# A change to a kernel

A Trainium2 kernel in raw Bass. Each change is traced through the code before it is run; then its result is given, and at the end why.

## The inputs

From the reference program:

~~~python
kernel_name = 'mk_gps_d1_gnn_r8_8de486'
~~~

The reference program's inputs, by name, type and shape:

~~~text
x: float32 [6250, 512]
src: int32 [100000]
dst: int32 [100000]
L0_gnn_self_w: float32 [512, 512]
L0_gnn_self_b: float32 [512]
L0_gnn_neigh_w: float32 [512, 512]
L0_gnn_neigh_b: float32 [512]
L0_mix_Wq: float32 [512, 512]
L0_mix_bq: float32 [512]
L0_mix_Wk: float32 [512, 512]
L0_mix_bk: float32 [512]
L0_mix_Wv: float32 [512, 512]
L0_mix_bv: float32 [512]
L0_mix_Wo: float32 [512, 512]
L0_mix_bo: float32 [512]
L0_mix_W1: float32 [512, 256]
L0_mix_b1: float32 [256]
L0_mix_W2: float32 [256, 512]
L0_mix_b2: float32 [512]
L0_mix_g1: float32 [512]
L0_mix_be1: float32 [512]
L0_mix_g2: float32 [512]
L0_mix_be2: float32 [512]
L0_ffn_Wr: float32 [512, 8]
L0_ffn_br: float32 [8]
L0_ffn_W1: float32 [8, 512, 256]
L0_ffn_b1: float32 [8, 256]
L0_ffn_W2: float32 [8, 256, 512]
L0_ffn_b2: float32 [8, 512]
~~~

## The kernel

This version passes the check below. Parts that the changes do not touch are left out, as marked.

~~~python
from contextlib import ExitStack
import concourse.bass as bass
from concourse import mybir
F32 = mybir.dt.float32
F32R = mybir.dt.float32r
I32 = mybir.dt.int32
U32 = mybir.dt.uint32
ALU = mybir.AluOpType
ACT = mybir.ActivationFunctionType
AX = mybir.AxisListType
P = 128
EPS_LN = 1e-5
EPS_FLOW = 1e-6
class Flow:
    def __init__(self, sem, n=1, ahead=2):
        self.sem, self.n, self.credit = sem, n, ahead * n
    def after(self, t, k=None):
# ... lines 18 to 28 left out
def give_credit(eng, flows):
    for f in flows:
        for sem in (f.sems if isinstance(f, Transfers) else [f.sem]):
            if f.credit:
                eng.sem_inc(sem, f.credit)
def stages(eng, tiles, *parts, first=0, period=2, peel=0):
    low, high = min(a for a, _ in parts), max(a for a, _ in parts)
    def turn(t, phase):
        for ahead, step in parts:
            if not isinstance(t, int) or first <= t + ahead < tiles:
                step(t + ahead, (phase + ahead) % period)
    start = first - low + peel
    looped = max(0, (tiles - 1 - high - start) // period * period)
    for t in range(first - high, start):
        turn(t, t % period)
    if looped:
        with eng.Fori(start, start + looped - period + 1, period) as i:
            for q in range(period):
                turn(i + q if q else i, (start + q) % period)
    for t in range(start + looped, tiles - low):
        turn(t, t % period)
def gps_layer_kernel(nc, x, src, dst, self_wT, self_b, neigh_wT, neigh_b, Wq, bq, Wk, bk, Wv, bv, Wo, bo,
                     W1, b1, W2, b2, g1, be1, g2, be2, Wr, br, E1, e1b, E2, e2b, out):
    N, D = x.shape
# ... lines 53 to 56 left out
    C = D // P
    H = 8
    DH = D // H
    HID = W1.shape[1]
    HC = HID // P
    EXPERTS = E1.shape[0]
# ... lines 63 to 68 left out
    HT = (N + EXPERTS * (P - 1)) // P
# ... lines 70 to 80 left out
    def tile_rows(d, t, rows=P):
        return d[bass.ds(t * P, rows), :]
    def dram(name, shape, dt=F32):
        return nc.dram_tensor(name, shape, dt, kind="Internal").ap()
# ... lines 85 to 96 left out
    def sem(name):
        live.append(nc.alloc_semaphore(name=name))
        return live[-1]
# ... lines 100 to 109 left out
    class Scope:
        def __init__(self):
            self.stack = ExitStack()
        def sb(self, name, shape, dt=F32):
            return self.stack.enter_context(nc.sbuf_tensor(name, shape, dt))
        def ps(self, name, shape, dt=F32):
            return self.stack.enter_context(nc.psum_tensor(name, shape, dt))
        def two(self, name, shape, dt=F32):
            return [self.sb(f"{name}{s}", shape, dt) for s in range(2)]
        def close(self):
            self.stack.close()
# ... lines 121 to 129 left out
    def row_statistics(e, stats, mean, var, tmp, made):
        m0, m1 = stats[:, :, 1], stats[:, :, 4]
        e.tensor_tensor(mean[:, :], m0, m1, ALU.add).then_inc(made, 1)
        e.tensor_tensor(tmp[:, :], m0, m1, ALU.subtract).then_inc(made, 1)
# ... lines 134 to 143 left out
    def scatter_step(e, dest, places, recs, rows, columns, to, rec, first, scat, f_slot):
        def scatter(t, s):
# ... lines 146 to 148 left out
            e.tensor_copy(to[s][0:rows, 0:columns], places[0:rows, column]).then_inc(f_slot.sem, 1)
# ... lines 150 to 153 left out
            for j in range(columns):
                e.indirect_dma_start(dest, bass.IndirectOffsetOnAxis(to[s][0:rows, j:j + 1], 0),
                                     rec[s][0:rows, 2 * j:2 * j + 2], None).then_inc(scat.sems[s], 16)
        return scatter
    def scatter_records(e, dest, places, recs, rows, columns, to, rec, first, turns, scat, f_slot):
# ... lines 159 to 161 left out
        if turns > 2:
            stages(e, turns, (0, scatter), first=2)
        for t in range(max(0, turns - 2), turns):
            e.wait_ge(scat.sems[t % 2], scat.after(t, t % 2))
    with top:
# ... lines 167 to 174 stand in the diff
        assert FUSED * STEPS < ETILES // GRP
        assert SCAT_E * SCAT_LAST == SCAT * (SCAT_TURNS - SCAT_A - SCAT_B - SCAT_C)
        assert SCAT * SCAT_TURNS == EJ
        ident = G.sb("ident", [P, P])
        ones = G.sb("ones", [P, P])
# ... lines 180 to 183 left out
        both = G.sb("both", [P, TILES, 2 * EXPERTS])
        br_rows = G.sb("br_rows", [P, EXPERTS])
        expert_of_tile = G.sb("expert_of_tile", [1, ST], I32)
        Till = Scope()
        bucket_of_tile = Till.sb("bucket_of_tile", [1, RT], I32)
        b2_rows = Till.sb("b2_rows", [P, D])
        wr_pair = Till.sb("wr_pair", [P, C, 2, EXPERTS], F32R)
        Held = Scope()
# ... lines 192 to 197 stand in the diff
        place_i = Held.sb("place_i", [P, EJ], I32)
        records = Held.sb("records", [P, EJ, 2], I32)
        to8 = Held.two("to8", [P, SCAT], I32)
        rec8 = Held.two("rec8", [P, 2 * SCAT], I32)
        M = Scope()
# ... lines 203 to 223 left out
        S = Scope()
# ... lines 225 to 305 left out
        with nc.Block() as block:
# ... lines 307 to 335 left out
            def _(e):
# ... lines 337 to 339 left out
                e.memset(ones[:, :], 1.0).then_inc(s_cons, 1)
# ... lines 341 to 358 left out
                e.memset(qsum[:, :], 0.0).then_inc(s_cons, 1)
                e.memset(ksum[:, :], 0.0).then_inc(s_cons, 1)
# ... lines 361 to 368 left out
            def _(e):
# ... lines 370 to 380 left out
                e.matmul(ps_e[0:TILES, 128:129], in_tiles, ones[:, 0:1], start=True, stop=True).then_inc(s_emm, 1)
# ... lines 382 to 421 left out
            def _(e):
# ... lines 423 to 490 left out
                e.tensor_tensor(ends[:, :], ends[:, :], padded[:, :], ALU.subtract).then_inc(s_count, 1)
# ... lines 492 to 495 left out
                for b in range(LOOKED):
# ... lines 497 to 501 left out
                    if b < TILES:
                        rows = rows_of(b)
                        if g == 0:
                            e.wait_ge(xs_in.sems[t % 2], xs_in.after(t, t % 2))
                        e.bn_stats(stats[0:rows, b, :], xs[t % 2][0:rows, g, :]).then_inc(f_xs.sem, 1)
# ... lines 507 to 546 left out
                for i, n in enumerate(names):
                    for c in range(C):
                        e.wait_ge(s_hi, C * i + c + 1)
                        e.scalar_tensor_tensor(out=wlo[n][:, c, :], in0=raw[i][:, c, :],
                                               scalar=gcol[:, c:c + 1] if folded[n] else 1.0,
                                               in1=whi[n][:, c, :].bitcast(F32), op0=ALU.mult,
                                               op1=ALU.subtract).then_inc(s_lo, 1)
# ... lines 554 to 559 left out
        B = Scope()
# ... lines 561 to 568 left out
        V = B.two("V", [P, D])
# ... lines 570 to 588 left out
        with nc.Block() as block:
            @block.sync
            def _(e):
                give_credit(e, flows)
                def front(t, s):
                    rows = rows_of(t)
                    e.wait_ge(f_xn.sem, f_xn.freed(t))
                    e.dma_start(X[s][0:rows, :], tile_rows(x, t, rows)).then_inc(x_in.sems[s], 16)
# ... lines 597 to 608 left out
            def _(e):
                def front(t, s):
# ... lines 611 to 613 left out
                    e.tensor_scalar(XN[s][:, :], X[s][:, :], mean_all[:, bass.ds(t, 1)],
                                    rs_all[:, bass.ds(t, 1)], ALU.subtract, ALU.mult).then_inc(f_xn.sem, 1)
# ... lines 616 to 632 left out
                def sums(t, s):
                    rows = rows_of(t)
                    e.wait_ge(f_acc.sem, f_acc.after(t - 1))
                    e.wait_ge(f_made["q"].sem, f_made["q"].after(t))
                    e.tensor_tensor(qsum[0:rows, :], qsum[0:rows, :], Q[s][0:rows, :], ALU.add)\
                        .then_inc(f_acc.sem, 1)
                    e.wait_ge(f_made["k"].sem, f_made["k"].after(t))
                    e.tensor_tensor(ksum[0:rows, :], ksum[0:rows, :], K[s][0:rows, :], ALU.add)\
                        .then_inc(f_acc.sem, 1)
# ... lines 642 to 661 left out
            def _(e):
                def front(t, s):
                    e.wait_ge(f_pt.sem, f_pt.after(t))
                    e.wait_ge(f_prod.sem, f_prod.freed(t))
                    e.activation(XH[s][:, :, :], PT[s][:, :, :], ACT.Copy).then_inc(f_hi.sem, 1)
# ... lines 667 to 676 left out
        Cs = Scope()
        G7 = 7
        turns7 = TILES // G7
        assert turns7 * G7 == TILES
        Q = Cs.two("Qc", [P, G7, D])
        K = Cs.two("Kc", [P, G7, D])
# ... lines 683 to 693 stand in the diff
        e_sum = Cs.sb("e_sum", [P, H])
        head_mask = Cs.sb("head_mask", [H, D])
        picked = QA[0:H, 0:2, :]
        wo_raw = K[turns7 % 2]
        XN = Cs.two("XNc", [P, D])
        XH = Cs.two("XHc", [P, C, P], F32R)
# ... lines 700 to 718 stand in the diff
        s_sums = sem("s_sums")
        s_kvn = sem("s_kvn")
        s_esum = sem("s_esum")
# ... lines 722 to 726 left out
        q_in, k_in = transfers("q_in"), transfers("k_in")
        f_sum = flow("f_sum", 6)
        f_use = flow("f_use")
        q_in3, k_in3, v_in3 = transfers("q_in3"), transfers("k_in3"), transfers("v_in3")
        f_dot = flow("f_dot", 5)
# ... lines 732 to 743 left out
        with nc.Block() as block:
            @block.sync
            def _(e):
# ... lines 747 to 749 left out
                def load_sums(t, s):
                    e.wait_ge(f_use.sem, f_use.freed(t))
                    e.dma_start(Q[s][:, :, :], turn_rows_of(q_d, t)).then_inc(q_in.sems[s], 16)
                    e.dma_start(K[s][:, :, :], turn_rows_of(k_d, t)).then_inc(k_in.sems[s], 16)
                load_sums(0, 0)
                load_sums(1, 1)
                stages(e, turns7, (0, load_sums), first=2)
                def load_mix(t, s):
                    e.wait_ge(f_kv.sem, f_kv.freed(t))
                    e.dma_start(K[s][:, :, :], turn_rows_of(k_d, t)).then_inc(k_in3.sems[s], 16)
                    e.dma_start(Q[s][:, :, :], turn_rows_of(q_d, t)).then_inc(q_in3.sems[s], 16)
                    e.dma_start(V[s][:, :, :], turn_rows_of(v_d, t)).then_inc(v_in3.sems[s], 16)
# ... lines 762 to 767 stand in the diff
                e.dma_start(wo_raw[:, 0:C, :], Wo.rearrange("(c p) n -> p c n", p=P)).then_inc(s_wo, 16)
# ... lines 769 to 774 stand in the diff
                e.memset(head_mask[:, :], 1.0).then_inc(s_mask, 1)
                e.wait_ge(s_mask, 2)
# ... lines 777 to 783 left out
            def _(e):
                e.matmul(PQ[:, :], ones[:, :], qsum[:, :], start=True, stop=True).then_inc(s_rowmm, 1)
                e.matmul(PK[:, :], ones[:, :], ksum[:, :], start=True, stop=True).then_inc(s_rowmm, 1)
# ... lines 787 to 797 left out
                def tile_products(t, s, i, second):
                    u, b = side_tile(t, s, i, second)
                    turn_tile(u + 1, 1 - b)
                    e.wait_ge(f_lo.sem, f_lo.after(u))
                    e.wait_ge(f_y.sem, f_y.after(u - 1))
# ... lines 803 to 810 stand in the diff
                        last = isinstance(t, int) and t == turns7 - 1 and g == G7 - 1
                        e.matmul(PSI[0:H, :], inv[s][0:rows, g, 0:H], Q[s][0:rows, g, :], start=False, stop=last)
                        mm = e.matmul(PSO[0:H, :], inv[s][0:rows, g, H:2 * H], K[s][0:rows, g, :], start=False,
                                      stop=last)
                    mm.then_inc(f_use.sem, 1)
# ... lines 816 to 823 stand in the diff
                         stop=False)
                def kv(t, s):
# ... lines 826 to 828 left out
                    for g in range(G7):
                        rows = rows_in(t, g)
# ... lines 831 to 841 left out
                e.matmul(PSI[:, 0:H], ones[:, :], e_sum[:, :], start=True, stop=True).then_inc(s_rowmm, 1)
# ... lines 843 to 852 left out
            def _(e):
                def exps(t, s):
                    e.wait_ge(f_dot.sem, f_dot.after(t))
                    e.activation(ex[s][:, :, 0:H], dots[s][:, :, 0:H], ACT.Exp, scale=-1.0).then_inc(f_exp.sem, 1)
                    e.activation(ex[s][:, :, H:2 * H], dots[s][:, :, H:2 * H], ACT.Exp).then_inc(f_exp.sem, 1)
                def high_tile(u, b):
                    if not_last(u):
                        e.wait_ge(f_pt.sem, f_pt.after(u))
                        e.wait_ge(f_sp.sem, f_sp.freed(u))
                        e.activation(XH[b][:, :, :], PT[:, :, :], ACT.Copy).then_inc(f_hi.sem, 1)
# ... lines 863 to 870 left out
                def tile_out(t, s, i, second):
# ... lines 872 to 877 left out
                    e.activation(YO[b][:, :], PN[:, :], ACT.Copy).then_inc(f_y.sem, 1)
# ... lines 879 to 883 left out
                def sides2(t, s):
                    for i in range(SIDE2):
# ... lines 886 to 894 stand in the diff
                for c in range(C):
                    e.wait_ge(s_wmm, c + 1)
                    e.activation(wmix_hi[:, c, :], PW[c % 2][:, :], ACT.Copy).then_inc(s_whi, 1)
# ... lines 898 to 905 stand in the diff
                def low_tile(u, b):
                    if not_last(u):
                        e.wait_ge(f_hi.sem, f_hi.after(u))
                        e.tensor_tensor(XL[b][:, :, :], PT[:, :, :], XH[b][:, :, :].bitcast(F32), ALU.subtract)\
# ... lines 910 to 916 left out
                def dot(t, s, ins, f, row_of_q, row_of_k, between):
                    e.wait_ge(f.sem, f.after(t - 1))
                    for i, (b, row) in enumerate(((Q, row_of_q), (K, row_of_k))):
                        e.wait_ge(ins[i].sems[s], ins[i].after(t, s))
                        if i:
                            e.wait_ge(f.sem, f.after(t, 2))
                        e.scalar_tensor_tensor(out=QA[:, :, :], in0=b[s][:, :, :], scalar=EPS_FLOW,
                                               in1=row[:, :].unsqueeze(1).broadcast_to([P, G7, D]),
                                               op0=ALU.add, op1=ALU.mult).then_inc(f.sem, 1)
                        between(2 * i)
                        e.wait_ge(f.sem, f.after(t, 2 * i + 1))
                        e.tensor_reduce(dots[s][:, :, i * H:(i + 1) * H], heads(QA), AX.X, ALU.add)\
                            .then_inc(f.sem, 1)
                        between(2 * i + 1)
                    e.wait_ge(f.sem, f.after(t, 4))
# ... lines 932 to 938 stand in the diff
                    e.tensor_copy(scale_all[:, bass.ds(G7 * t, G7), :], inv[s][:, :, 0:H]).then_inc(f_sum.sem, 1)
                def sums_turn(t, s):
                    def between(i):
                        if i < SIDE1:
                            tile_self(t, s, i, False)
                    if isinstance(t, int) and t == turns7 - 1:
                        for i in range(SIDE1):
                            tile_self(t, s, i, False)
# ... lines 947 to 965 stand in the diff
                    return a.unsqueeze(3).broadcast_to([P, G7, H, DH])
                def mix(t, s):
                    e.wait_ge(f_exp.sem, f_exp.after(t))
                    e.tensor_scalar(alloc[:, :, :], ex[s][:, :, 0:H], 1.0, None, ALU.add).then_inc(f_mul.sem, 1)
# ... lines 970 to 977 left out
                    if isinstance(t, int) and t == turns7 - 1:
                        e.tensor_tensor(e_acc[:, 0:G7 - 1, :], e_acc[:, 0:G7 - 1, :], ex[s][:, 0:G7 - 1, H:2 * H],
                                        ALU.add)
                        e.tensor_tensor(e_acc[0:TAIL, G7 - 1, :], e_acc[0:TAIL, G7 - 1, :],
                                        ex[s][0:TAIL, G7 - 1, H:2 * H], ALU.add).then_inc(f_mul.sem, 1)
# ... lines 983 to 985 left out
                def mix_turn(t, s):
                    def between(i):
# ... lines 988 to 996 left out
                e.wait_ge(f_mul.sem, f_mul.after(turns7 - 1))
# ... lines 998 to 1000 left out
                e.reciprocal(e_inv[:, :], PSI[:, 0:H]).then_inc(s_kvn, 1)
# ... lines 1002 to 1004 left out
                e.wait_ge(f_kv.sem, f_kv.after(turns7 - 1))
                for c in range(C):
                    for h in range(P // DH):
                        r = slice(h * DH, (h + 1) * DH)
                        ins = e.scalar_tensor_tensor(out=kv_blocks[r, c, :], in0=PKV[r, c, :],
                                                     scalar=e_inv[r, c * (P // DH) + h:c * (P // DH) + h + 1],
                                                     in1=block_mask[r, :], op0=ALU.mult, op1=ALU.mult)
                    ins.then_inc(s_kvn, 1)
                for c in range(C):
                    e.wait_ge(s_whi, c + 1)
                    e.tensor_tensor(wmix_lo[:, c, :], PW[c % 2][:, :], wmix_hi[:, c, :].bitcast(F32),
                                    ALU.subtract).then_inc(s_wlo, 1)
        Cs.close()
        Wn.close()
        clear_semaphores()
        R = Scope()
        agg = R.sb("agg", [P, TILES * D])
        Wm = Scope()
        w1_hi = Wm.sb("w1_hi", [P, C, HID], F32R)
# ... lines 1024 to 1043 stand in the diff
        UH = Es.two("UH", [P, C, P], F32R)
        UL = Es.two("UL", [P, C, P], F32R)
        HB = Es.sb("HB", [P, HID])
        HG = Es.two("HG", [P, HID])
        HH = Es.sb("HH", [P, HC, P], F32R)
        HL = Es.sb("HL", [P, HC, P], F32R)
        X = Es.two("Xe", [P, D])
        XN = Es.two("XNe", [P, D])
        Y = Es.two("Ye", [P, D])
# ... lines 1053 to 1058 stand in the diff
        sc = Es.two("sc_e", [P, 1])
        PTQ = Es.ps("PTQ", [P, C, P])
        PTU = Es.ps("PTU", [P, C, P])
        PO = Es.ps("PO", [P, D])
# ... lines 1063 to 1079 stand in the diff
        xm_out = transfers("xm_out", period=XMS)
        f_qs = flow("f_qs")
        f_tq = flow("f_tq")
# ... lines 1083 to 1101 left out
        f_sum = flow("f_sum4")
        f_xm = flow("f_xm")
        flows = [f_slot, scat, x_in, xn_in, qs_in, xm_out, f_qs, f_tq, f_qh, f_ql, f_po, f_xnb, f_y, f_st, f_mv, f_dev, f_rs,
                 f_tu, f_uh, f_ul, f_ph, f_hb, f_hg, f_th, f_hh, f_hl, f_pf, f_sum, f_xm]
        AGG_FIRST, AGG_SIZE, AGG_LOADS = 3, 7, 2
        AGG_REST = TILES - AGG_FIRST * AGG_SIZE
        assert AGG_REST % AGG_LOADS == 0 and AGG_REST // AGG_LOADS < FRONT
        def by_two(step):
            return lambda t, s: step(t, s % 2)
        with nc.Block() as block:
# ... lines 1112 to 1126 stand in the diff
                def load_x(t, s):
                    rows = rows_of(t)
                    e.wait_ge(f_sum.sem, f_sum.freed(t))
                    e.dma_start(X[s][0:rows, :], tile_rows(x, t, rows)).then_inc(x_in.sems[s], 16)
# ... lines 1131 to 1141 left out
            def _(e):
                scatter = scatter_step(e, rec_d, place_i, records, P, SCAT_E, to8, rec8,
                                       SCAT * (SCAT_A + SCAT_B + SCAT_C), scat, f_slot)
                stages(e, SCAT_LAST, (0, scatter))
                for s in range(2):
# ... lines 1147 to 1166 stand in the diff
                    for c in range(C):
                        mm = e.transpose(PTU[:, c, :], Y[s][:, c * P:(c + 1) * P], ident[:, :])
                    mm.then_inc(f_tu.sem, 1)
                def attention(t, s):
                    e.wait_ge(f_ql.sem, f_ql.after(t))
                    e.wait_ge(f_y.sem, f_y.after(t - 1))
                    split_products(e, PO[:, :], QH[s], QL[s], wmix_hi, wmix_lo, C).then_inc(f_po.sem, 1)
# ... lines 1174 to 1179 stand in the diff
                    e.wait_ge(f_ql.sem, f_ql.after(t - 1))
                    for c in range(C):
                        mm = e.transpose(PTQ[:, c, :], QS[s][:, c * P:(c + 1) * P], ident[:, :])
                    mm.then_inc(f_tq.sem, 1)
# ... lines 1184 to 1189 stand in the diff
                    e.wait_ge(f_hl.sem, f_hl.after(t - 1))
                    for m in range(HC):
                        mm = e.transpose(PHT[:, m, :], HG[s][:, m * P:(m + 1) * P], ident[:, :])
                    mm.then_inc(f_th.sem, 1)
                stages(e, FRONT, (1, turn_y), (2, attention), (1, first_products), (3, turn_q),
# ... lines 1195 to 1212 stand in the diff
                    e.activation(UH[s][:, :, :], PTU[:, :, :], ACT.Copy).then_inc(f_uh.sem, 1)
                def gelu(t, s):
# ... lines 1215 to 1217 left out
                def high_q(t, s):
                    e.wait_ge(f_tq.sem, f_tq.after(t))
                    e.wait_ge(f_po.sem, f_po.freed(t))
                    e.activation(QH[s][:, :, :], PTQ[:, :, :], ACT.Copy).then_inc(f_qh.sem, 1)
                def high_hidden(t, s):
                    e.wait_ge(f_th.sem, f_th.after(t))
                    e.wait_ge(f_pf.sem, f_pf.after(t - 1))
                    e.activation(HH[:, :, :], PHT[:, 0:HC, :], ACT.Copy).then_inc(f_hh.sem, 1)
# ... lines 1226 to 1229 left out
                def load_agg(t, s):
                    if not (isinstance(t, int) and t >= AGG_REST // AGG_LOADS):
                        for i in range(AGG_LOADS):
                            u = AGG_FIRST * AGG_SIZE + AGG_LOADS * t + i
                            e.dma_start(agg[:, bass.ds(u * D, D)], tile_rows(self_d, u)).then_inc(s_agg, 16)
# ... lines 1235 to 1262 stand in the diff
                        .then_inc(f_low.sem, 1)
                def low_u(t, s):
# ... lines 1265 to 1269 left out
                def scaled_q(t, s):
                    e.wait_ge(qs_in.sems[s], qs_in.after(t, s))
                    rows = QS[s][:, :].rearrange("p (h d) -> p h d", h=H)
                    e.tensor_tensor(rows, rows, scale_all[:, bass.ds(t, 1), :].rearrange("p t h -> p (t h)")
                                    .unsqueeze(2).broadcast_to([P, H, DH]), ALU.mult).then_inc(f_qs.sem, 1)
                def xn_with_bias(t, s):
                    e.wait_ge(xn_in.sems[s], xn_in.after(t, s))
                    e.tensor_tensor(XN[s][:, :], XN[s][:, :], bo_rows[:, :], ALU.add).then_inc(f_xnb.sem, 1)
                def y_statistics(t, s):
                    e.wait_ge(f_po.sem, f_po.after(t))
                    e.wait_ge(f_xnb.sem, f_xnb.after(t))
                    e.wait_ge(f_sum.sem, f_sum.freed(t))
                    e.wait_ge(f_tu.sem, f_tu.freed(t))
                    e.wait_ge(f_dev.sem, f_dev.freed(t))
                    e.tensor_tensor(Y[s][:, :], PO[:, :], XN[s][:, :], ALU.add).then_inc(f_y.sem, 1)
# ... lines 1285 to 1298 left out
                def sum_up(t, s):
                    e.wait_ge(x_in.sems[s % 2], x_in.after(t, s % 2))
                    e.wait_ge(xm_out.sems[s], xm_out.freed(t, s))
                    e.tensor_tensor(XM[s][:, :], X[s % 2][:, :], Y[s % 2][:, :], ALU.add).then_inc(f_sum.sem, 1)
                def mixed(t, s):
                    e.wait_ge(f_pf.sem, f_pf.after(t))
                    e.wait_ge(f_sum.sem, f_sum.after(t))
                    e.tensor_tensor(XM[s][:, :], PF[:, :], XM[s][:, :], ALU.add).then_inc(f_xm.sem, 1)
# ... lines 1307 to 1327 left out
        QS = place_i[:, 0:D].bitcast(F32)
# ... lines 1329 to 1349 left out
        f_pf, f_sum, f_xm = flow("f_pf5"), flow("f_sum5"), flow("f_xm5")
# ... lines 1351 to 1357 left out
        with nc.Block() as block:
            @block.sync
            def _(e):
# ... lines 1361 to 1367 left out
                def load_x(m, rows=P):
                    e.dma_start(X[0:rows, :], tile_rows(x, m + FRONT, rows)).then_inc(x_in.sems[0], 16)
# ... lines 1370 to 1372 left out
                def tile(m, rows=P):
# ... lines 1374 to 1377 left out
                    e.wait_ge(f_sum.sem, f_sum.after(m))
# ... lines 1379 to 1401 left out
            def _(e):
# ... lines 1403 to 1425 left out
                def first_products(m):
                    e.wait_ge(f_ul.sem, f_ul.after(m))
                    split_products(e, PM[:, 0:HID], AH, AL, w1_hi, w1_lo, C).then_inc(f_ph.sem, 1)
# ... lines 1429 to 1433 left out
                def second_products(m):
                    e.wait_ge(f_hl.sem, f_hl.after(m))
                    split_products(e, PM[:, :], HH, HL, w2_hi, w2_lo, HC).then_inc(f_pf.sem, 1)
# ... lines 1437 to 1445 left out
            def _(e):
                def tile(m):
                    e.wait_ge(f_tq.sem, f_tq.after(m))
                    e.wait_ge(f_ph.sem, f_ph.after(m - 1))
                    e.activation(AH[:, :, :], PMT[:, :, :], ACT.Copy).then_inc(f_qh.sem, 1)
                    e.wait_ge(f_tu.sem, f_tu.after(m))
                    e.wait_ge(f_po.sem, f_po.after(m))
                    e.activation(AH[:, :, :], PMT[:, :, :], ACT.Copy).then_inc(f_uh.sem, 1)
# ... lines 1454 to 1460 left out
                    e.activation(HH[:, :, :], PMT[:, 0:HC, :], ACT.Copy).then_inc(f_hh.sem, 1)
                woven(e, tile)
            @block.vector
            def _(e):
# ... lines 1465 to 1481 left out
                def add(t, j, b):
                    rows = agg[:, bass.ds(b * D, D)]
                    e.wait_ge(f_add.sem, f_add.after(t, j) if j else f_add.after(t - 1))
                    e.wait_ge(f_emm.sem, f_emm.after(t, j + 1))
                    e.tensor_tensor(rows, rows, PA[j][:, :], ALU.add).then_inc(f_add.sem, 1)
                def scaled_q(m):
                    e.wait_ge(qs_in.sems[0], qs_in.after(m, 0))
                    rows = QS.rearrange("p (h d) -> p h d", h=H)
                    e.tensor_tensor(rows, rows, scale_all[:, bass.ds(m + FRONT, 1), :].rearrange("p t h -> p (t h)")
                                    .unsqueeze(2).broadcast_to([P, H, DH]), ALU.mult).then_inc(f_qs.sem, 1)
                def xn_with_bias(m):
                    e.wait_ge(xn_in.sems[0], xn_in.after(m, 0))
                    e.tensor_tensor(XN, XN, bo_rows[:, :], ALU.add).then_inc(f_xnb.sem, 1)
# ... lines 1495 to 1568 left out
        Es = Scope()
# ... lines 1570 to 1596 left out
        with nc.Block() as block:
# ... lines 1598 to 1661 left out
            def _(e):
                def x1_of(t, s):
                    rows = agg[:, bass.ds(t * D, D)]
# ... lines 1665 to 1667 left out
                def x1_statistics(t, s):
                    rows = agg[:, bass.ds(t * D, D)]
# ... lines 1670 to 1705 left out
        ONCE = 7
        BATCHES = 2 * TILES // ONCE
# ... lines 1708 to 1716 left out
        RAWS = 4
# ... lines 1718 to 1778 left out
        with nc.Block() as block:
# ... lines 1780 to 1821 left out
            def _(e):
# ... lines 1823 to 1841 left out
                for b in range(BATCHES):
                    e.wait_ge(s_vals, 2 * b + 2)
                    half, first = 2 * b // BATCHES, 2 * b % BATCHES == 0
# ... lines 1845 to 1872 left out
            def _(e):
# ... lines 1874 to 1939 left out
                for b in range(BATCHES):
                    s, half, t0 = b % 2, 2 * b // BATCHES, ONCE * b % TILES
# ... lines 1942 to 1973 left out
        ROUND = 8
# ... lines 1975 to 1983 left out
        PH = [F3.ps(f"PHm{s}", [P, D]) for s in range(2)]
        PHT = [F3.ps(f"PHTm{s}", [P, C, P]) for s in range(2)]
# ... lines 1986 to 2013 left out
        with nc.Block() as block:
# ... lines 2015 to 2021 left out
            def _(e):
# ... lines 2023 to 2054 left out
                stages(e, ST, (AHEAD, gather_from(zx2_d)), (-1, scatter_to(out, slice(D, 2 * D))),
                       first=HT, period=ROUND)
                all_out(ST)
            @block.tensor
            def _(e):
# ... lines 2060 to 2094 left out
                for first, after in ((0, HT), (HT, ST)):
                    stages(e, after, (0, first_products), (2, turn_rows), (-1, second_products), (0, turn_hidden),
                           first=first, period=ROUND, peel=ROUND - 1)
# ... lines 2098 to 2115 left out
            def _(e):
# ... lines 2117 to 2147 left out
                for first, after in ((0, HT), (HT, ST)):
                    stages(e, after, (0, bias), (2, low_rows), (0, sum_rows), (-1, outputs), (0, low_hidden),
                           first=first, period=ROUND, peel=ROUND - 1)
# ... lines 2151 to 2177 left out
~~~

## The check

Each version is built for the chip and then run in the instruction-level simulator with its race detector on. The run must end, and the outputs must be finite and agree with the reference within bounds. A version can fail by a data race, a semaphore race, a deadlock, NaN or inf, wrong values, a read of memory that it has not written, or a refusal by the build. The simulator fills memory that was never written with NaN and refuses most reads of bytes that still belong to an earlier tile. The race detector takes semaphore waits and drains, with what follows from them, as order. Queue order serves between TensorE's matmuls and transposes, except in the row-tile case below; on another engine it does not order a compute instruction's write after an earlier compute instruction's read, whatever the distance. It also counts as data races, when nothing orders them, two engines on one PSUM bank and 32-partition quadrant, reads included; two matmuls from different row tiles of one tiling mode into one bank and quadrant; and two Pool instructions in which different Q7 cores both read or both write the same 16 partitions, the cores being counted from each operand's start partition. A wait on an engine's compute instruction covers its earlier compute instructions. Most reads of SBUF or PSUM bytes last written under another tensor's name are refused, padding included.

## Change 1, to the kernel above

~~~diff
--- before.py
+++ after.py
@@ -167,8 +167,8 @@
         G = Scope()
         SCAT = 17
         SCAT_TURNS = EJ // SCAT
-        SCAT_A, SCAT_B, SCAT_C = 2, 18, 19
-        SCAT_E, SCAT_LAST = 7, 17
+        SCAT_A, SCAT_B, SCAT_C = 2, 18, 22
+        SCAT_E, SCAT_LAST = 4, 17
         FUSED = 34
         FRONT = TILES - FUSED
         STEPS = 4
@@ -192,6 +192,7 @@
         qsum = Held.sb("qsum", [P, D])
         ksum = Held.sb("ksum", [P, D])
         block_mask = Held.sb("block_mask", [P, P])
+        b1_rows = Held.sb("b1_rows", [P, HID])
         rs_all = Held.sb("rs_all", [P, TILES])
         mean_all = Held.sb("mean_all", [P, TILES])
         r2_all = Held.sb("r2_all", [P, TILES])
@@ -683,11 +684,8 @@
         V = Cs.two("Vc", [P, G7, D])
         QA = Cs.sb("QA", [P, G7, D])
         KA = QA
-        q_row = Cs.sb("q_row", [P, D])
-        k_row = Cs.sb("k_row", [P, D])
         dots = Cs.two("dots", [P, G7, 2 * H])
         inv = Cs.two("inv", [P, G7, 2 * H])
-        ex = Cs.two("ex", [P, G7, 2 * H])
         alloc = Cs.sb("alloc", [P, G7, H])
         alloc_inv = Cs.sb("alloc_inv", [P, G7, H])
         e_acc = Cs.sb("e_acc", [P, G7, H])
@@ -700,19 +698,39 @@
         XL = Cs.two("XLc", [P, C, P], F32R)
         YO = Cs.two("YOc", [P, D])
         SO = Cs.two("SOc", [P, D])
+        w1_mid = [half[:, i * HID:(i + 1) * HID] for half in (qsum, ksum) for i in range(C // 2)]
+        assert C * HID == 2 * D and D == 2 * HID
+        raw1 = V[0][:, 0:2, :].rearrange("p a (b n) -> p (a b) n", n=HID)
+        be2_wide = V[0][:, 2, :].rearrange("p (c m) -> p c m", c=C)
+        wr_raw = V[0][:, 3, 0:C * EXPERTS].rearrange("p (c n) -> p c n", c=C)
+        b1raw = V[0][0:1, 4, 0:HID]
+        g2col, be2col = V[0][:, 5, 0:C], V[0][:, 5, C:2 * C]
         kv_blocks = QA[:, 2, :].rearrange("p (c m) -> p c m", c=C)
         e_inv = Cs.sb("e_inv", [P, H])
         PQ = Cs.ps("PQ", [P, D])
         PK = Cs.ps("PK", [P, D])
         PSI = Cs.ps("PSI", [P, D])
         PSO = Cs.ps("PSO", [P, D])
+        EXW = G7 * 2 * H
+        ex = [PSO[:, s * EXW:(s + 1) * EXW].rearrange("p (g m) -> p g m", g=G7) for s in range(2)]
         PKV = Cs.ps("PKV", [P, C, P])
         PW = [Cs.ps(f"PW{s}", [P, D]) for s in range(2)]
         PT = Cs.ps("PTc", [P, C, P])
+        front_bank = PKV[:, :, :].rearrange("p c m -> p (c m)")
+        column_sums, bias_sums = front_bank[:, 0:HID], front_bank[:, HID:2 * HID]
         PN, PS = PW
         SIDE1, SIDE2 = 3, 4
         assert (SIDE1 + SIDE2) * turns7 == TILES
         s_wo = sem("s_wo")
+        s_raw_f = sem("s_raw_f")
+        s_rows_f = sem("s_rows_f")
+        s_wide_f = sem("s_wide_f")
+        s_scaled_f = sem("s_scaled_f")
+        s_bsum_f = sem("s_bsum_f")
+        s_mid_f = sem("s_mid_f")
+        s_router_hi = sem("s_router_hi")
+        s_router_lo = sem("s_router_lo")
+        RAWS = 5
         s_mask = sem("s_mask")
         s_row = sem("s_row")
         s_rowmm = sem("s_rowmm")
@@ -762,6 +780,9 @@
                 e.wait_ge(f_use.sem, f_use.after(turns7 - 2))
                 load_mix(1, 1)
                 e.wait_ge(f_use.sem, f_use.after(turns7 - 1))
+                e.wait_ge(s_bsum_f, 1)
+                e.wait_ge(s_scaled_f, C)
+                e.wait_ge(s_router_lo, 1)
                 load_mix(0, 0)
                 stages(e, turns7, (0, load_mix), first=2)
                 e.wait_ge(f_kv.sem, f_kv.after(turns7 - 2))
@@ -769,6 +790,7 @@
                 for f in (y_out, self_out):
                     for s in range(2):
                         e.wait_ge(f.sems[s], f.after(TILES - 1 - s, (TILES - 1 - s) % 2))
+                e.wait_ge(s_rows_f, 16 * 2)
             @block.gpsimd
             def _(e):
                 e.memset(e_acc[:, :, :], 0.0).then_inc(s_mask, 1)
@@ -803,8 +825,19 @@
                     split_products(e, PN[:, :], XH[b], XL[b], whi["neigh"], wlo["neigh"], C).then_inc(f_np.sem, 1)
                     e.wait_ge(f_so.sem, f_so.after(u - 1))
                     split_products(e, PS[:, :], XH[b], XL[b], whi["self"], wlo["self"], C).then_inc(f_sp.sem, 1)
+                def front_weights():
+                    e.wait_ge(s_scaled_f, C)
+                    for c in range(C):
+                        e.matmul(column_sums, ones[:, :], w1_mid[c], start=(c == 0), stop=(c == C - 1))
+                    e.wait_ge(s_wide_f, C)
+                    e.matmul(bias_sums, ones[0:1, :], b1raw, start=True, stop=False)
+                    for c in range(C):
+                        mm = e.matmul(bias_sums, be2_wide[:, c, :], raw1[:, c, :], start=False, stop=(c == C - 1))
+                    mm.then_inc(s_bsum_f, 1)
                 def sums(t, s):
                     tile_products(t, s, 0, False)
+                    if isinstance(t, int) and t == 0:
+                        front_weights()
                     e.wait_ge(f_sum.sem, f_sum.after(t, 5))
                     for g in range(G7):
                         rows = rows_in(t, g)
@@ -816,8 +849,10 @@
                     for i in range(1, SIDE1):
                         tile_products(t, s, i, False)
                 turn_tile(0, 0)
-                stages(e, turns7, (0, sums))
+                sums(0, 0)
+                stages(e, turns7, (0, sums), first=1)
                 e.wait_ge(s_sums, 2)
+                e.wait_ge(s_mid_f, C + 1)
                 e.matmul(PQ[:, :], ones[0:H, :], picked[:, 0, :], start=True, stop=True).then_inc(s_rowmm, 1)
                 e.matmul(PK[:, :], ones[0:H, :], picked[:, 1, :], start=True, stop=True).then_inc(s_rowmm, 1)
                 e.matmul(PKV[:, :, :].rearrange("p c m -> p (c m)"), zeros[:, 0:P], zeros[:, :], start=True,
@@ -886,9 +921,19 @@
                         tile_out(t, s, i, True)
                 for u in range(2):
                     load_xn(u, u)
+                e.dma_start(raw1, W1.rearrange("(c p) n -> p c n", p=P)).then_inc(s_raw_f, 16)
+                e.dma_start(g2col, g2).then_inc(s_raw_f, 16)
+                e.dma_start(be2col, be2).then_inc(s_raw_f, 16)
+                e.dma_start(wr_raw, Wr.rearrange("(c p) n -> p c n", p=P)).then_inc(s_raw_f, 16)
+                e.dma_start(b1raw, b1.rearrange("(a n) -> a n", a=1)).then_inc(s_raw_f, 16)
                 high_tile(0, 0)
                 load_xn(2, 0)
+                for rows, b in ((b2_rows, b2), (br_rows, br)):
+                    e.dma_start(rows[:, :], b.rearrange("(a n) -> a n", a=1).broadcast_to(list(rows.shape)))\
+                        .then_inc(s_rows_f, 16)
                 sides1(0, 0)
+                e.wait_ge(s_raw_f, 16 * RAWS)
+                e.activation(wr_pair[:, :, 0, :], wr_raw, ACT.Copy).then_inc(s_router_hi, 1)
                 stages(e, turns7, (0, sides1), first=1)
                 stages(e, turns7, (0, sides2), (1, exps))
                 store_self(TILES - 1, (TILES - 1) % 2)
@@ -898,8 +943,8 @@
             @block.vector
             def _(e):
                 e.wait_ge(s_rowmm, 2)
-                e.tensor_scalar(q_row[:, :], PQ[:, :], EPS_FLOW, None, ALU.add).then_inc(s_row, 1)
-                e.tensor_scalar(k_row[:, :], PK[:, :], EPS_FLOW, None, ALU.add).then_inc(s_row, 1)
+                e.tensor_scalar(PQ[:, :], PQ[:, :], EPS_FLOW, None, ALU.add).then_inc(s_row, 1)
+                e.tensor_scalar(PK[:, :], PK[:, :], EPS_FLOW, None, ALU.add).then_inc(s_row, 1)
                 e.wait_ge(s_row, 2)
                 def heads(a):
                     return a[:, :, :].rearrange("p g (h d) -> p g h d", h=H)
@@ -932,7 +977,7 @@
                 def no_side(i):
                     pass
                 def sums(t, s, between):
-                    dot(t, s, (q_in, k_in), f_sum, k_row, q_row, between)
+                    dot(t, s, (q_in, k_in), f_sum, PK, PQ, between)
                     e.wait_ge(f_use.sem, f_use.freed(t))
                     e.reciprocal(inv[s][:, :, :], dots[s][:, :, :]).then_inc(f_sum.sem, 1)
                     e.wait_ge(f_sum.sem, f_sum.after(t, 5))
@@ -947,19 +992,33 @@
                     else:
                         sums(t + 1, 1 - s, between)
                 low_tile(0, 0)
+                e.wait_ge(s_raw_f, 16 * RAWS)
+                for c in range(C):
+                    e.tensor_scalar(w1_mid[c], raw1[:, c, :], g2col[:, c:c + 1], None, ALU.mult).then_inc(s_scaled_f, 1)
+                for c in range(C):
+                    e.tensor_scalar(be2_wide[:, c, :], ones[:, :], be2col[:, c:c + 1], None, ALU.mult)\
+                        .then_inc(s_wide_f, 1)
                 sums(0, 0, no_side)
+                e.wait_ge(s_bsum_f, 1)
+                for c in range(C):
+                    e.scalar_tensor_tensor(out=w1_mid[c], in0=column_sums, scalar=-1.0 / D, in1=w1_mid[c],
+                                           op0=ALU.mult, op1=ALU.add).then_inc(s_mid_f, 1)
+                e.tensor_copy(b1_rows[:, :], bias_sums).then_inc(s_mid_f, 1)
                 stages(e, turns7, (0, sums_turn))
+                e.wait_ge(s_router_hi, 1)
+                e.tensor_tensor(wr_pair[:, :, 1, :], wr_raw, wr_pair[:, :, 0, :].bitcast(F32), ALU.subtract)\
+                    .then_inc(s_router_lo, 1)
                 e.wait_ge(f_use.sem, f_use.after(turns7 - 1))
                 e.wait_ge(s_mask, 4)
                 e.tensor_tensor(picked[:, 0, :], PSI[0:H, :], head_mask[:, :], ALU.mult).then_inc(s_sums, 1)
                 e.tensor_tensor(picked[:, 1, :], PSO[0:H, :], head_mask[:, :], ALU.mult).then_inc(s_sums, 1)
                 e.wait_ge(s_rowmm, 4)
-                e.tensor_scalar(q_row[:, :], PQ[:, :], EPS_FLOW, None, ALU.add).then_inc(s_row, 1)
-                e.tensor_scalar(k_row[:, :], PK[:, :], EPS_FLOW, None, ALU.add).then_inc(s_row, 1)
+                e.tensor_scalar(PQ[:, :], PQ[:, :], EPS_FLOW, None, ALU.add).then_inc(s_row, 1)
+                e.tensor_scalar(PK[:, :], PK[:, :], EPS_FLOW, None, ALU.add).then_inc(s_row, 1)
                 e.wait_ge(s_row, 4)
                 def dots3(t, s, between):
                     e.wait_ge(f_exp.sem, f_exp.freed(t))
-                    dot(t, s, (q_in3, k_in3), f_dot, k_row, q_row, between)
+                    dot(t, s, (q_in3, k_in3), f_dot, PK, PQ, between)
                     e.tensor_scalar(dots[s][:, :, H:2 * H], dots[s][:, :, H:2 * H], -1.0, 1.0, ALU.max, ALU.min)\
                         .then_inc(f_dot.sem, 1)
                 def wide(a):
@@ -1024,20 +1083,7 @@
         w1_lo = Wm.sb("w1_lo", [P, C, HID], F32R)
         w2_hi = Wm.sb("w2_hi", [P, HC, D], F32R)
         w2_lo = Wm.sb("w2_lo", [P, HC, D], F32R)
-        b1_rows = Wm.sb("b1_rows", [P, HID])
         bo_rows = Wm.sb("bo_rows", [P, D])
-        Once = Scope()
-        raw1 = Once.sb("w1_raw", [P, C, HID])
-        raw2 = Once.sb("w2_raw", [P, HC, D])
-        w1_mid = Once.sb("w1_mid", [P, C, HID])
-        g2col = Once.sb("g2col", [P, C])
-        be2col = Once.sb("be2col", [P, C])
-        be2_wide = Once.sb("be2_wide", [P, C, P])
-        wr_raw = Once.sb("wr_raw", [P, C, EXPERTS])
-        br_raw = Once.sb("br_raw", [1, EXPERTS])
-        b1raw = Once.sb("b1raw", [1, HID])
-        brow2 = Once.sb("brow2", [1, 2, D])
-        Once.close()
         Es = Scope()
         QH = Es.two("QH", [P, C, P], F32R)
         QL = Es.two("QL", [P, C, P], F32R)
@@ -1053,6 +1099,7 @@
         XMS = 4
         XM = [*Es.two("XMe", [P, D]), qsum, ksum]
         QS = Es.two("QSe", [P, D])
+        raw2 = Es.sb("w2_raw", [P, HC, D])
         stats = Es.two("stats_e", [P, 6])
         mv = Es.two("mv_e", [P, 2])
         rs = Es.two("rs_e", [P, 1])
@@ -1063,17 +1110,11 @@
         PH = Es.ps("PH", [P, D])
         PHT = Es.ps("PHT", [P, C, P])
         PF = Es.ps("PF", [P, D])
-        PR = Es.ps("PR", [P, D])
         s_in4 = sem("s_in4")
         s_agg = sem("s_agg")
-        s_wide4 = sem("s_wide4")
-        s_mm4 = sem("s_mm4")
         s_hi4 = sem("s_hi4")
-        s_v4 = sem("s_v4")
-        s_scaled = sem("s_scaled")
-        s_mean4 = sem("s_mean4")
-        s_mid4 = sem("s_mid4")
-        column_sums = PHT[:, :, :].rearrange("p c n -> p (c n)")[:, 0:HID]
+        s_lo4 = sem("s_lo4")
+        s_rows4 = sem("s_rows4")
         f_slot = flow("f_slot_e", 2)
         scat = transfers("scat_e", SCAT_E, credit=0)
         x_in, xn_in, qs_in = transfers("x_in4"), transfers("xn_in4"), transfers("qs_in4")
@@ -1112,15 +1153,8 @@
             @block.sync
             def _(e):
                 give_credit(e, flows)
-                e.dma_start(raw1[:, :, :], W1.rearrange("(c p) n -> p c n", p=P)).then_inc(s_in4, 16)
                 e.dma_start(raw2[:, :, :], W2.rearrange("(c p) n -> p c n", p=P)).then_inc(s_in4, 16)
-                e.dma_start(wr_raw[:, :, :], Wr.rearrange("(c p) n -> p c n", p=P)).then_inc(s_in4, 16)
-                e.dma_start(br_raw[:, :], br.rearrange("(a n) -> a n", a=1)).then_inc(s_in4, 16)
-                e.dma_start(g2col[:, :], g2).then_inc(s_in4, 16)
-                e.dma_start(be2col[:, :], be2).then_inc(s_in4, 16)
-                e.dma_start(b1raw[:, :], b1.rearrange("(a n) -> a n", a=1)).then_inc(s_in4, 16)
-                e.dma_start(brow2[:, 0, :], bo.rearrange("(a n) -> a n", a=1)).then_inc(s_in4, 16)
-                e.dma_start(brow2[:, 1, :], b2.rearrange("(a n) -> a n", a=1)).then_inc(s_in4, 16)
+                e.dma_start(bo_rows[:, :], bo.rearrange("(a n) -> a n", a=1).broadcast_to([P, D])).then_inc(s_rows4, 16)
                 def load_qs(t, s):
                     e.wait_ge(f_tq.sem, f_tq.freed(t))
                     e.dma_start(QS[s][:, :], tile_rows(q_d, t)).then_inc(qs_in.sems[s], 16)
@@ -1147,20 +1181,6 @@
                     e.wait_ge(scat.sems[s], scat.after(SCAT_LAST - 1 - s, (SCAT_LAST - 1 - s) % 2))
             @block.tensor
             def _(e):
-                e.wait_ge(s_in4, 16 * 9)
-                e.matmul(PO[:, :], ones[0:1, :], brow2[:, 0, :], start=True, stop=True)
-                e.matmul(PF[:, :], ones[0:1, :], brow2[:, 1, :], start=True, stop=True)
-                e.matmul(PR[:, 0:EXPERTS], ones[0:1, :], br_raw[:, :], start=True, stop=True)
-                e.wait_ge(s_wide4, C)
-                e.matmul(PH[:, 0:HID], ones[0:1, :], b1raw[:, :], start=True, stop=False)
-                for c in range(C):
-                    mm = e.matmul(PH[:, 0:HID], be2_wide[:, c, :], raw1[:, c, :], start=False, stop=(c == C - 1))
-                mm.then_inc(s_mm4, 1)
-                e.wait_ge(s_scaled, C)
-                for c in range(C):
-                    mm = e.matmul(column_sums, ones[:, :], w1_mid[:, c, :], start=(c == 0), stop=(c == C - 1))
-                mm.then_inc(s_mean4, 1)
-                e.wait_ge(s_v4, 4)
                 def turn_y(t, s):
                     e.wait_ge(f_y.sem, f_y.after(t))
                     e.wait_ge(f_ul.sem, f_ul.after(t - 1))
@@ -1174,6 +1194,7 @@
                 def first_products(t, s):
                     e.wait_ge(f_ul.sem, f_ul.after(t))
                     e.wait_ge(f_hb.sem, f_hb.after(t - 1))
+                    e.wait_ge(s_lo4, 1)
                     split_products(e, PH[:, 0:HID], UH[s], UL[s], w1_hi, w1_lo, C).then_inc(f_ph.sem, 1)
                 def turn_q(t, s):
                     e.wait_ge(f_qs.sem, f_qs.after(t))
@@ -1184,6 +1205,7 @@
                 def second_products(t, s):
                     e.wait_ge(f_hl.sem, f_hl.after(t))
                     e.wait_ge(f_xm.sem, f_xm.after(t - 1))
+                    e.wait_ge(s_lo4, 2)
                     split_products(e, PF[:, :], HH, HL, w2_hi, w2_lo, HC).then_inc(f_pf.sem, 1)
                 def turn_hidden(t, s):
                     e.wait_ge(f_hg.sem, f_hg.after(t))
@@ -1195,18 +1217,16 @@
                        (0, second_products), (1, turn_hidden))
             @block.scalar
             def _(e):
+                for c in range(C):
+                    e.activation(w1_hi[:, c, :], w1_mid[c], ACT.Copy).then_inc(s_hi4, 1)
+                e.wait_ge(s_in4, 16)
+                for c in range(HC):
+                    e.activation(w2_hi[:, c, :], raw2[:, c, :], ACT.Copy).then_inc(s_hi4, 1)
                 for i in range(AGG_FIRST):
                     n = AGG_SIZE
                     e.dma_start(agg[:, i * n * D:(i + 1) * n * D].rearrange("p (t d) -> p t d", d=D),
                                 self_d[i * n * P:(i + 1) * n * P, :].rearrange("(t p) d -> p t d", p=P))\
                         .then_inc(s_agg, 16)
-                e.wait_ge(s_in4, 16 * 9)
-                e.activation(wr_pair[:, :, 0, :], wr_raw[:, :, :], ACT.Copy).then_inc(s_hi4, 1)
-                for c in range(HC):
-                    e.activation(w2_hi[:, c, :], raw2[:, c, :], ACT.Copy).then_inc(s_hi4, 1)
-                for c in range(C):
-                    e.wait_ge(s_mid4, c + 1)
-                    e.activation(w1_hi[:, c, :], w1_mid[:, c, :], ACT.Copy).then_inc(s_hi4, 1)
                 def high_u(t, s):
                     e.wait_ge(f_tu.sem, f_tu.after(t))
                     e.wait_ge(f_ph.sem, f_ph.freed(t))
@@ -1235,28 +1255,14 @@
                 stages(e, FRONT, (1, high_u), (1, deviation), (2, load_agg), (1, gelu), (3, high_q), (1, high_hidden))
             @block.vector
             def _(e):
-                e.wait_ge(s_in4, 16 * 9)
                 for c in range(C):
-                    e.tensor_scalar(be2_wide[:, c, :], ones[:, :], be2col[:, c:c + 1], None, ALU.mult)\
-                        .then_inc(s_wide4, 1)
-                for c in range(C):
-                    e.tensor_scalar(w1_mid[:, c, :], raw1[:, c, :], g2col[:, c:c + 1], None, ALU.mult)\
-                        .then_inc(s_scaled, 1)
-                e.wait_ge(s_mean4, 1)
-                for c in range(C):
-                    e.scalar_tensor_tensor(out=w1_mid[:, c, :], in0=column_sums, scalar=-1.0 / D,
-                                           in1=w1_mid[:, c, :], op0=ALU.mult, op1=ALU.add).then_inc(s_mid4, 1)
-                e.wait_ge(s_hi4, 1 + HC)
-                e.tensor_tensor(w2_lo[:, :, :], raw2[:, :, :], w2_hi[:, :, :].bitcast(F32), ALU.subtract)
-                e.wait_ge(s_hi4, C + 1 + HC)
-                e.tensor_tensor(w1_lo[:, :, :], w1_mid[:, :, :], w1_hi[:, :, :].bitcast(F32), ALU.subtract)
-                e.wait_ge(s_mm4, 1)
-                e.tensor_tensor(wr_pair[:, :, 1, :], wr_raw[:, :, :], wr_pair[:, :, 0, :].bitcast(F32), ALU.subtract)
-                e.tensor_copy(b1_rows[:, :], PH[:, 0:HID]).then_inc(s_v4, 1)
-                e.tensor_copy(br_rows[:, :], PR[:, 0:EXPERTS]).then_inc(s_v4, 1)
-                e.tensor_copy(bo_rows[:, :], PO[:, :]).then_inc(s_v4, 1)
-                e.tensor_copy(b2_rows[:, :], PF[:, :]).then_inc(s_v4, 1)
-                e.wait_ge(s_v4, 4)
+                    e.wait_ge(s_hi4, c + 1)
+                    ins = e.tensor_tensor(w1_lo[:, c, :], w1_mid[c], w1_hi[:, c, :].bitcast(F32), ALU.subtract)
+                ins.then_inc(s_lo4, 1)
+                e.wait_ge(s_hi4, C + HC)
+                e.tensor_tensor(w2_lo[:, :, :], raw2[:, :, :], w2_hi[:, :, :].bitcast(F32), ALU.subtract)\
+                    .then_inc(s_lo4, 1)
+                e.wait_ge(s_rows4, 16)
                 def low(to, bank, hi, f_high, f_low, t):
                     e.wait_ge(f_high.sem, f_high.after(t))
                     e.tensor_tensor(to[:, :, :], bank, hi[:, :, :].bitcast(F32), ALU.subtract)\
~~~

### Trace

1. Hunks in order.
- SCAT_C becomes 22 and SCAT_E 4.
- b1_rows moves to Held.
- q_row, k_row and the SBUF ex go.
- w1_mid becomes views of qsum and ksum. The raws become views of V[0].
- ex becomes two views of PSO. column_sums and bias_sums become halves of PKV. New semaphores and RAWS = 5 appear.
- Sync gets waits before load_mix(0, 0) and on s_rows_f.
- PE gets front_weights, a peeled sums(0, 0) and a wait on s_mid_f.
- ACT gets five raw loads, two row loads and the router copy.
- DVE adds EPS_FLOW in place in PQ and PK, scales W1, makes be2_wide, centres w1_mid, and makes b1_rows and the router low part.
- The fourth block loses Once, PR and the old preparation. It gains raw2 in Es, s_lo4 and s_rows4.

2. Scatter counts. The assert is `SCAT_E * SCAT_LAST == SCAT * (SCAT_TURNS - SCAT_A - SCAT_B - SCAT_C)`. The old form 7 * 17 = 17 * (T - 39) gives T = 46. The new one gives 4 * 17 = 68 and 17 * (46 - 42) = 68. It holds. The Pool start offset uses the same sum.

3. Do the V[0] views fit, and who fills them? C = 4, D = 512, HID = 256. raw1 takes rows 0 and 1 of V[0], be2_wide row 2, wr_raw row 3, b1raw row 4 and the columns row 5, all below G7 = 7. ACT issues exactly five loads on s_raw_f, and ACT and DVE both wait for 16 * RAWS = 80, the full count. be2_wide is written by DVE and PE waits `s_wide_f, C`. RAWS = 4 is assigned only after this block has closed.

4. Is V[0] refilled too early? load_mix(0, 0) waits for s_bsum_f (PE reads of raw1, be2_wide and b1raw), for s_scaled_f 4 and for s_router_lo 1. The last is the DVE subtraction, which itself waited for the ACT router copy. load_mix(1, 1) touches V[1] only. These three waits cover every reader.

5. Is w1_mid over qsum safe? PE reads qsum and ksum in the row matmuls that raise s_rowmm. DVE begins with `e.wait_ge(s_rowmm, 2)` and writes w1_mid later, so the write after read is ordered. The in-place centring follows s_bsum_f, whose matmul comes after the column matmuls on PE.

6. Can front_weights hang? On DVE the order is low_tile(0, 0), raw wait, four scalings, four widenings, sums(0), wait s_bsum_f. On PE it is tile_products(0), front_weights, then f_sum.after(0, 5). PE needs only s_scaled_f and s_wide_f, raised before DVE waits for PE. ACT issues its loads before high_tile(0, 0). Its router copy comes after sides1(0, 0), and DVE needs that copy only after every sums turn. No cycle appears.

7. PKV bank. The column group finishes at c = 3, then the bias group starts in the other half. A start clears bits of the whole bank but no data, as the Trainium skill's PSUM page says, and the column group is complete, so its sums stay. DVE reads both halves after s_bsum_f. PE reuses PKV after `e.wait_ge(s_mid_f, C + 1)`, that is 5: four centrings and the b1 copy. Closed.

8. Peeled PE loop. TILES is 49 and turns7 = 7: with first=1 start is 1, looped is (7 - 1 - 0 - 1) // 2 * 2 = 4, so t = 1..4 loop and 5, 6 are unrolled. Slot 1 goes with t = 1, and the last t remains an int, so `last` is still seen.

9. PQ and PK as rows. `scalar_tensor_tensor` reads Q or K from SBUF and one PSUM row operand, so only one tensor input is from PSUM. The next PE write to PQ waits s_sums 2, after all DVE reads. The in-place add writes fp32. Legal and ordered.

10. Fourth block. ACT reads w1_mid and raises s_hi4; DVE waits c + 1 for each piece. w2_lo waits 4 + 2 = 6. XM[2] is qsum: does sum_up(2) overwrite w1_mid under its readers? Y(2) needs f_po.after(2). PE runs attention(2) in turn 0, after first_products(0) in turn -1, which waited s_lo4 1. The chain covers the DVE reads, and s_hi4 covers those of ACT. bo_rows waits for s_rows4 16.

11. Space. Es gains 4 KiB for raw2, Held gains 1 KiB, and Wm loses 1 KiB. The total cannot be formed.

12. ex in PSO. EXW = 7 * 16 = 112, so ex[0] is columns 0..111 and ex[1] columns 112..223 of one 2 KiB bank, on all 128 partitions. ACT writes `ex[s]` after only `f_dot.after(t)`. DVE reads in mix(t) after only `f_exp.after(t)`. The old SBUF slots kept exps(t+1) off the bytes that mix(t) reads. PSO's earlier PE writes and the picked read are over by dots3(0), so the question is only ACT against DVE.

13. By hand. DVE finishes dots3(0) and f_dot reaches after(0); ACT writes ex[0]. If DVE then does dots3(1) before mix(0), its clamp raises f_dot to after(1), ACT begins exps(1) into columns 112..223, and DVE enters mix(0), reading columns 0..111 for the alloc add and the e_acc sum. f_exp.after(0) was met earlier, so nothing holds either. The same bank and quadrants meet, which the PSUM page counts as a collision whatever the columns. If mix(0) comes before dots3(1), f_dot.after(1) covers the reads and all is ordered.

14. Which order is it? The body of mix_turn is left out. Printed signs: ACT runs `(0, sides2), (1, exps)`, one turn ahead; ex and dots have two slots; dots3 waits `f_exp.freed(t)`, two turns back. With mix first, one slot would have served and the DVE would stall behind sides2 each turn. These signs favour dots3(t+1) before mix(t), without proving it. In that order turns 0, 1 and every middle turn collide; only the last, with no next exps, is clean.

15. Weighing. The new V[0], qsum and PKV uses are each closed by a wait. The two ex slots in one PSO bank have no printed wait that keeps exps(t+1) from mix(t)'s reads, and the double slots suggest that overlap. The forecast is a PSUM bank conflict between ACT and DVE. A pass remains possible if the unseen mix_turn puts mix first; space is a lesser doubt.

Verdict before the run: it fails with a data race (chance of passing: 45 in 100).

### Result

The version passed the check. It also gave the right result on a Trainium2 chip.

## Why change 1 passed

A near version failed with a data race:

~~~text
PsumBankConflict: PSUM bank conflict (core 0): DVE READ(PKV) and the earlier PE WRITE(PKV) both use PSUM bank 4, partitions 0-31, and nothing orders them: the earlier instruction is PE instruction #2178 and engine DVE is only synchronized with PE instructions through #2173.
Prior Instruction I-2847 :  PE Matmult out=[dt.float32@PKV_set+256:[[512, 128], [1, 256]]] in=[dt.float32@Vc0_set+768:[[3584, 128], [1, 256]], dt.float32@Vc0_set+1408:[[3584, 128], [1, 128]]] start_tensor_calc=False stop_tensor_calc=True tile_size=(128, 128) tile_position=(0, 0)  update:S[s_bsum_f]++1
[cut]
~~~

From that version to this one:

~~~diff
--- before.py
+++ after.py
@@ -727,5 +727,4 @@
         s_wide_f = sem("s_wide_f")
         s_scaled_f = sem("s_scaled_f")
-        s_colsum_f = sem("s_colsum_f")
         s_bsum_f = sem("s_bsum_f")
         s_mid_f = sem("s_mid_f")
@@ -830,6 +829,5 @@
                     e.wait_ge(s_scaled_f, C)
                     for c in range(C):
-                        mm = e.matmul(column_sums, ones[:, :], w1_mid[c], start=(c == 0), stop=(c == C - 1))
-                    mm.then_inc(s_colsum_f, 1)
+                        e.matmul(column_sums, ones[:, :], w1_mid[c], start=(c == 0), stop=(c == C - 1))
                     e.wait_ge(s_wide_f, C)
                     e.matmul(bias_sums, ones[0:1, :], b1raw, start=True, stop=False)
@@ -1002,9 +1000,8 @@
                         .then_inc(s_wide_f, 1)
                 sums(0, 0, no_side)
-                e.wait_ge(s_colsum_f, 1)
+                e.wait_ge(s_bsum_f, 1)
                 for c in range(C):
                     e.scalar_tensor_tensor(out=w1_mid[c], in0=column_sums, scalar=-1.0 / D, in1=w1_mid[c],
                                            op0=ALU.mult, op1=ALU.add).then_inc(s_mid_f, 1)
-                e.wait_ge(s_bsum_f, 1)
                 e.tensor_copy(b1_rows[:, :], bias_sums).then_inc(s_mid_f, 1)
                 stages(e, turns7, (0, sums_turn))
~~~

The place closest to breaking is PKV. `column_sums` and `bias_sums` are two halves of one bank, `front_bank[:, 0:HID]` and `front_bank[:, HID:2 * HID]`. PE fills the first half, then runs `ones[0:1, :], b1raw` and four `be2_wide` matmuls into the second. DVE reads `column_sums` only after `e.wait_ge(s_bsum_f, 1)`. The increment sits on the last bias matmul, so no PE write into the bank is still open. PE returns to the bank only after `e.wait_ge(s_mid_f, C + 1)`, which is 4 + 1 = 5 DVE instructions.

The near version waited on `s_colsum_f`, raised by the last column matmul, and put the `s_bsum_f` wait only before `tensor_copy`. The message shows that gap: DVE reads PKV in bank 4, synchronized with PE through #2173. PE #2178, the matmul to `PKV_set+256` that updates `s_bsum_f`, is five instructions later, matching the five bias matmuls.

The rule, stated in the check and on the Trainium skill's PSUM page, is that two engines conflict per bank and quadrant, even at disjoint columns.

For `ex` in PSO, the pass shows the detector found the accesses ordered. Likely the DVE reads of mix(t) stand before the last `f_dot` increment of turn t + 1. No message names that order.

The trace in hindsight. Step 14 went wrong. It inferred a DVE order that no printed line gives: the ACT parts `(0, sides2), (1, exps)`, the two `ex` slots and `f_exp.freed(t)` were taken as signs that dots3(t+1) precedes mix(t). The ACT parts and the credit wait fit either DVE order. The slot pair was simply carried over from the removed `Cs.two("ex", ...)`, so it says nothing about the order. Step 13 had already written down the ordered case: with the mix reads first, `e.wait_ge(f_dot.sem, f_dot.after(t))` in `exps` covers them. The printed lines thus established no unordered pair, and step 15 should not have ranked the doubt above a pass.

Step 7 was right about the waits and the has_written bits, but thin. It noted that DVE reads both halves after `s_bsum_f`, without saying that the early wait matters for `column_sums` itself because the bias matmuls share its bank. That was the riskiest new access, and its closing line was printed. The recounts in steps 2, 3, 8 and 10 hold. No other fault was named.

To carry over. When two results are packed into one PSUM bank, check that the reader is ordered against every write by another engine into that bank and its quadrants, not just into its own columns. A slot count carried over from the old buffer is no evidence of instruction order.
